# A change to a kernel

A Trainium2 kernel in raw Bass. Each change is traced through the code before it is run; then its result is given, and at the end why.

## The inputs

From the reference program:

~~~python
kernel_name = 'mk_prb_d1_jaxref_r8_040e68'
_drawn_inputs = setup_inputs
def setup_inputs(seed: int=0):
    np.random.seed(seed)
    _w = jnp.asarray
    def _L0_attn_setup():
        import jax, jax.numpy as jnp
        import numpy as np
        from jax import lax
        B, L, H = (2, 128, 256)
        E, N, TR, K = (512, 16, 128, 4)
        key = jax.random.key(seed)
        ks = jax.random.split(key, 10)
        s = lambda d: 1.0 / np.sqrt(d)
        return {'input_states': jax.random.normal(ks[0], (B, L, H), jnp.float32), 'W_in': jax.random.normal(ks[1], (H, 2 * E), jnp.float32) * s(H), 'conv_kernel': jax.random.normal(ks[2], (E, 1, K), jnp.float32) * s(K), 'conv_bias': jax.random.normal(ks[3], (E,), jnp.float32) * 0.01, 'W_x': jax.random.normal(ks[4], (E, TR + 2 * N), jnp.float32) * s(E), 'W_dt': jax.random.normal(ks[5], (TR, E), jnp.float32) * s(TR), 'b_dt': jax.random.normal(ks[6], (E,), jnp.float32) * 0.01, 'W_out': jax.random.normal(ks[7], (E, H), jnp.float32) * s(E), 'A_log': jax.random.uniform(ks[8], (E, N), jnp.float32, 0.0, 2.0), 'D': jax.random.normal(ks[9], (E,), jnp.float32)}
    _L0_attn_in = _L0_attn_setup()
    def _L0_ffn_setup():
        import jax, jax.numpy as jnp
        import numpy as np
        B, S, H, E, K, I = (2, 128, 256, 32, 8, 96)
        key = jax.random.key(seed)
        ks = jax.random.split(key, 5)
        scaled = lambda k, shp, fan: jax.random.normal(k, shp, jnp.float32) * fan ** (-0.5)
        return {'hidden_states': jax.random.normal(ks[0], (B, S, H), jnp.float32), 'router_w': scaled(ks[1], (E, H), H), 'w_gate': scaled(ks[2], (E, H, I), H), 'w_up': scaled(ks[3], (E, H, I), H), 'w_down': scaled(ks[4], (E, I, H), I)}
    _L0_ffn_in = _L0_ffn_setup()
    _d = {'L0_attn_input_states': _L0_attn_in['input_states'], 'L0_attn_W_in': _L0_attn_in['W_in'], 'L0_attn_conv_kernel': _L0_attn_in['conv_kernel'], 'L0_attn_conv_bias': _L0_attn_in['conv_bias'], 'L0_attn_W_x': _L0_attn_in['W_x'], 'L0_attn_W_dt': _L0_attn_in['W_dt'], 'L0_attn_b_dt': _L0_attn_in['b_dt'], 'L0_attn_W_out': _L0_attn_in['W_out'], 'L0_attn_A_log': _L0_attn_in['A_log'], 'L0_attn_D': _L0_attn_in['D'], 'L0_ffn_router_w': _L0_ffn_in['router_w'], 'L0_ffn_w_gate': _L0_ffn_in['w_gate'], 'L0_ffn_w_up': _L0_ffn_in['w_up'], 'L0_ffn_w_down': _L0_ffn_in['w_down']}
    _x0 = _d['L0_attn_input_states']
    _d['L0_attn_input_states'] = jax.random.normal(jax.random.fold_in(jax.random.key(seed), 1), (16, 256, 256), dtype=_x0.dtype)
    del _x0
    return _d
def setup_inputs(seed=0):
    import zlib
    import numpy as np
    out = dict(_drawn_inputs(seed))
    spreads = {}
    factors = {'L0_attn_conv_bias': 8.0, 'L0_attn_b_dt': 22.201}
    for name, (base, spread) in spreads.items():
        noise = np.random.default_rng([zlib.crc32(name.encode()), seed]).standard_normal(out[name].shape)
        drawn = base * np.exp(spread * noise) if base else spread * noise
        out[name] = jnp.asarray(drawn.astype(out[name].dtype))
    for name, factor in factors.items():
        out[name] = (out[name] * factor).astype(out[name].dtype)
    return out
~~~

## The kernel

This version passes the check below.

~~~python
from contextlib import ExitStack
import concourse.bass as bass
from concourse import mybir
F32 = mybir.dt.float32
F32R = mybir.dt.float32r
ALU = mybir.AluOpType
ACT = mybir.ActivationFunctionType
AX_X = mybir.AxisListType.X
P = 128
def build(nc, x_d, w_in_d, conv_k_d, conv_b_d, w_x_d, w_dt_d, b_dt_d, w_out_d, a_log_d, d_d,
          router_d, w_gate_d, w_up_d, w_down_d, out_d):
    BLOCKS, T, H = x_d.shape
    E, NS = a_log_d.shape
    TAPS = conv_k_d.shape[2]
    R = w_dt_d.shape[0]
    X, _, U = w_gate_d.shape
    TT, HT, ET = T // P, H // P, E // P
    UT = X * U // P
    PAIRS = UT // 2
    TOPK = 8
    assert (TT, HT, ET, R, NS) == (2, 2, 4, P, 16) and BLOCKS % 2 == 0 and UT == 24
    HALVES = [2, 2, 1, 0, 2, 2, 2, 2, 2, 1, 1, 1, 2, 1, 1, 2]
    AHEAD = 4
    assert HALVES[0] == 2 and len(HALVES) == NS and sum(HALVES) == 2 * PAIRS
    def halves(s):
        return range(sum(HALVES[:s]), sum(HALVES[:s + 1]))
    PAIR_AT = [s for p in range(PAIRS) for s in range(NS) if 2 * p + 1 in halves(s)]
    FRONT = ["xnT", "hid0", "hid1", "logits", "weightsT", "low", "dt0", "dt1", "C"]
    STEP = {"xnT": 1, "hid0": 2, "hid1": 3, "logits": 4, "weightsT": 8, "low": 9, "dt0": 10, "dt1": 11, "C": 12}
    TAP_STEP = (5, 6)
    GATE_STEP = (13, 14)
    BY_SCALAR = [name for name in FRONT if name not in ("xnT", "logits")]
    NF, NA = len(FRONT), len(BY_SCALAR)
    BCH = 2
    CHUNKS = NS // BCH
    RING = 3
    WGROUPS = 4
    def pieces(p):
        found = []
        for t in range(2):
            at = (2 * p + t) * P
            for e in range(at // U, (at + P - 1) // U + 1):
                found.append((t, max(e * U - at, 0), min((e + 1) * U - at, P), e))
        return found
    assert all(len(pieces(p)) == 4 for p in range(PAIRS)) and PAIRS % RING == 0
    with ExitStack() as ctx:
        def sb(name, shape, dtype=F32):
            return ctx.enter_context(nc.sbuf_tensor(name, shape, dtype))
        def pb(name, shape):
            return ctx.enter_context(nc.psum_tensor(name, shape, F32))
        def sem(name):
            return ctx.enter_context(nc.semaphore(name))
        w_gate = [sb(f"w_gate_{x}", [P, HT, UT * P], F32R) for x in ("hi", "lo")]
        w_up = [sb(f"w_up_{x}", [P, HT, UT * P], F32R) for x in ("hi", "lo")]
        w_in = [sb(f"w_in_{x}", [P, HT, 2 * E], F32R) for x in ("hi", "lo")]
        router = [sb(f"router_{x}", [P, HT, X], F32R) for x in ("hi", "lo")]
        w_x = sb("w_x", [P, ET, R + 2 * NS])
        w_dt = sb("w_dt", [P, E])
        w_out = sb("w_out", [P, ET, H])
        ident = sb("ident", [P, P])
        neg_a = sb("neg_a", [P, ET, NS])
        conv_k = sb("conv_k", [P, ET, TAPS])
        conv_b = sb("conv_b", [P, ET])
        b_dt = sb("b_dt", [P, ET])
        d_quarter = sb("d_quarter", [P, ET])
        x_in = sb("x_in", [P, TT, H])
        stats = sb("stats", [P, TT, 6])
        moments = sb("moments", [P, TT, 2])
        var_eps = sb("var_eps", [P, TT])
        minus_half = sb("minus_half", [P, TT])
        eps = sb("eps", [P, TT])
        rstd = sb("rstd", [P, TT])
        xnT = [sb(f"xnT_{x}", [P, 2, HT, T], F32R) for x in ("hi", "lo")]
        lmax = sb("lmax", [P, TT])
        logit = sb("logit", [P, TT, X])
        expl = sb("expl", [P, TT, X])
        top = sb("top", [P, TT, TOPK])
        rest = sb("rest", [P, TT, X])
        topsum = sb("topsum", [P, TT])
        inv = sb("inv", [P, TT])
        rw = logit
        low = sb("low", [P, T])
        rwT = low[0:X, :]
        bcT = sb("bcT", [2 * NS, T])
        c_tok = sb("c_tok", [P, 2, TT, 2 * NS])
        PAD = TAPS - 1
        u2p = sb("u2p", [P, 2, ET, PAD + T])
        hp = u2p
        u2 = u2p[:, :, :, PAD:]
        dt = sb("dt", [P, 2, ET, T])
        conv = dt
        du2 = sb("du2", [P, 2, ET, T])
        tmp = du2
        gate2 = sb("gate2", [P, ET, T])
        b_rep = sb("b_rep", [P, 2, BCH, T])
        rw_rep = sb("rw_rep", [P, RING, 2, T])
        w_down = sb("w_down", [P, RING, 2, H])
        decay = sb("decay", [P, 2, ET, T])
        state = sb("state", [P, 2, ET, T])
        acc = sb("acc", [P, TT, E])
        moe = sb("moe", [P, RING, 2, T])
        res = sb("res", [P, TT, H])
        staging = [x.rearrange("p a b -> p (a b)") for x in (dt[:, 1, :, :], du2[:, 1, :, :], gate2[:, :, :], w_out[:, :, :])]
        router_rows = acc[0:X, 0, 0:H]
        pair_ps = pb("pair_ps", [P, 2, 2, 2, T])
        turn_ps = pb("turn_ps", [P, TT, E])
        out_ps = pb("out_ps", [P, TT, H])
        front_ps = pb("front_ps", [P, 2, T])
        rw_dram = nc.dram_tensor("rw_dram", [2, X, T], F32).ap()
        b_dram = nc.dram_tensor("b_dram", [2, NS, T], F32).ap()
        w_small_loaded = sem("w_small_loaded")
        w_front_loaded = sem("w_front_loaded")
        w_late_loaded = sem("w_late_loaded")
        staged = [sem(f"staged{k}") for k in range(len(staging))]
        split_hi = sem("split_hi")
        split = [sem(f"split_by_{x}") for x in ("vector", "pool")]
        router_hi = sem("router_hi")
        zeroed = sem("zeroed")
        started = sem("started")
        ident_ready = sem("ident_ready")
        router_turned = sem("router_turned")
        router_ready = sem("router_ready")
        a_exp = sem("a_exp")
        a_ready = sem("a_ready")
        x_loaded = sem("x_loaded")
        stats_ready = sem("stats_ready")
        moments_ready = sem("moments_ready")
        var_ready = sem("var_ready")
        rstd_ready = sem("rstd_ready")
        xn_ready = sem("xn_ready")
        front_filled = sem("front_filled")
        front_read_a = sem("front_read_a")
        front_read_v = sem("front_read_v")
        lmax_ready = sem("lmax_ready")
        expl_ready = sem("expl_ready")
        top_ready = sem("top_ready")
        rw_step = sem("rw_step")
        rw_ready = sem("rw_ready")
        rw_stored = sem("rw_stored")
        b_stored = sem("b_stored")
        xnT_hi = sem("xnT_hi")
        gate_filled = sem("gate_filled")
        gate_tanh = sem("gate_tanh")
        gate_read = sem("gate_read")
        conv_step = sem("conv_step")
        conv_tanh = sem("conv_tanh")
        u2_ready = sem("u2_ready")
        z_ready = sem("z_ready")
        soft_step = sem("soft_step")
        dt_ready = sem("dt_ready")
        du_ready = sem("du_ready")
        b_loaded = [sem(f"b_loaded{c}") for c in range(2)]
        rw_loaded = [sem(f"rw_loaded{m}") for m in range(RING)]
        w_down_loaded = [sem(f"w_down_loaded{m}") for m in range(RING)]
        decay_ready = sem("decay_ready")
        b_ready = sem("b_ready")
        scanned = sem("scanned")
        turned = sem("turned")
        added = sem("added")
        pair_filled = sem("pair_filled")
        pair_tanh = sem("pair_tanh")
        pair_mul = sem("pair_mul")
        pair_ready = sem("pair_ready")
        pair_used = sem("pair_used")
        y_turned = sem("y_turned")
        y_step = sem("y_step")
        y_ready = sem("y_ready")
        out_filled = sem("out_filled")
        res_loaded = sem("res_loaded")
        res_ready = sem("res_ready")
        stored = sem("stored")
        def wait_alone(eng, signal, value):
            if not isinstance(value, int):
                eng.wait_ge(started, 1)
            eng.wait_ge(signal, value)
        splits = [(w_in[0][:, k, :], w_in[1][:, k, :], w_in_d[k * P:(k + 1) * P, :]) for k in range(HT)]
        es, us = X // WGROUPS, X // WGROUPS * U
        for g in range(WGROUPS):
            for dst, src in ((w_gate, w_gate_d), (w_up, w_up_d)):
                for k in range(HT):
                    splits.append((dst[0][:, k, g * us:(g + 1) * us], dst[1][:, k, g * us:(g + 1) * us],
                                   src[g * es:(g + 1) * es, k * P:(k + 1) * P, :].rearrange("e p i -> p e i")))
        PER_STEP = [2, 0, 2, 0, 2, 0, 2, 2, 2, 2] + [0] * (NS - 10)
        IN_MAIN = [4]
        assert sum(PER_STEP) + sum(IN_MAIN) == len(splits)
        SPLIT_AT = [range(sum(PER_STEP[:s]), sum(PER_STEP[:s + 1])) for s in range(NS)]
        MAIN_SPLIT_AT = [range(sum(PER_STEP) + sum(IN_MAIN[:s]), sum(PER_STEP) + sum(IN_MAIN[:s + 1])) for s in range(NS)]
        EARLY_PAIR_STEP = (8, 10)
        def staged_part(k):
            return staging[k % len(staging)][:, 0:splits[k][0].shape[1]]
        def split_lo(eng, k):
            hi, lo, _ = splits[k]
            eng.wait_ge(split_hi, k + 1)
            eng.tensor_tensor(lo, staged_part(k), hi.bitcast(F32), ALU.subtract).then_inc(split[k % 2], 1)
        def wait_split(eng, count):
            for by in split:
                eng.wait_ge(by, count // 2)
        def first_pair(i, p=0):
            return isinstance(i, int) and i == 0 and p == 0
        def filled(i, name):
            return i * NF + FRONT.index(name) + 1
        def read_a(i, name):
            return i * NA + BY_SCALAR.index(name) + 1
        def blocks(eng, body):
            body(0, 0, True, False)
            with eng.Fori(0, (BLOCKS - 2) // 2) as g:
                body(2 * g + 1, 1, False, False)
                body(2 * g + 2, 0, False, False)
            body(BLOCKS - 1, 1, False, True)
        block = ctx.enter_context(nc.Block())
        @block.sync
        def _(sp):
            def tokens(dram, i):
                one = dram[i, :, :] if isinstance(i, int) else dram[bass.ds(i, 1), :, :].rearrange("o t h -> (o t) h")
                return one.rearrange("(c p) h -> p c h", p=P)
            def load_x(i):
                sp.dma_start(x_in[:, :, :], tokens(x_d, i)).then_inc(x_loaded, 16)
            def load_rw(q, p):
                for t, lo, hi, e in pieces(p):
                    sp.dma_start(rw_rep[lo:hi, p % RING, t, :], rw_dram[q, e:e + 1, :].broadcast_to([hi - lo, T])).then_inc(rw_loaded[p % RING], 16)
            def load_down(p, tiles=(0, 1)):
                for t in tiles:
                    rows = w_down_d.rearrange("e i h -> (e i) h")[(2 * p + t) * P:(2 * p + t + 1) * P, :]
                    sp.dma_start(w_down[:, p % RING, t, :], rows).then_inc(w_down_loaded[p % RING], 16)
            load_x(0)
            sp.dma_start(router_rows, router_d).then_inc(w_small_loaded, 16)
            sp.dma_start(neg_a[:, :, :], a_log_d.rearrange("(c p) n -> p c n", p=P)).then_inc(w_small_loaded, 16)
            sp.dma_start(conv_k[:, :, :], conv_k_d.rearrange("(c p) o k -> p c (o k)", p=P)).then_inc(w_small_loaded, 16)
            for dst, src in ((conv_b, conv_b_d), (b_dt, b_dt_d), (d_quarter, d_d)):
                sp.dma_start(dst[:, :], src.rearrange("(c p) -> p c", p=P), allow_slow_non_contiguous=True).then_inc(w_small_loaded, 16)
            for k, (hi, lo, src) in enumerate(splits):
                m = k % len(staging)
                if k >= len(staging):
                    sp.wait_ge(split[k % 2], (k - len(staging)) // 2 + 1)
                dst = staged_part(k)
                if len(src.shape) == 3:
                    dst = dst.rearrange("p (e i) -> p e i", e=es)
                sp.dma_start(dst, src).then_inc(staged[m], 16)
                if k == 13:
                    sp.wait_ge(front_filled, 1)
                    load_x(1)
                    sp.wait_ge(rw_stored, 16)
                    for p in range(2):
                        load_rw(0, p)
                    for p in range(RING):
                        load_down(p)
                if k == 1:
                    sp.dma_start(w_x[:, :, :], w_x_d.rearrange("(k p) e -> p k e", p=P)).then_inc(w_front_loaded, 16)
                    sp.dma_start(w_dt[:, :], w_dt_d).then_inc(w_front_loaded, 16)
            wait_split(sp, len(splits))
            sp.dma_start(w_out[:, :, :], w_out_d.rearrange("(k p) h -> p k h", p=P)).then_inc(w_late_loaded, 16)
            def store(i):
                wait_alone(sp, res_ready, i + 1)
                sp.dma_start(tokens(out_d, i), res[:, :, :]).then_inc(stored, 16)
            def residual(i, first):
                if not first:
                    wait_alone(sp, stored, i * 16)
                sp.dma_start(res[:, :, :], tokens(x_d, i)).then_inc(res_loaded, 16)
            def main(i, q, first, last, ahead):
                for p in range(PAIRS):
                    if p + 2 < PAIRS or not last:
                        if not (first and p == 0):
                            sp.wait_ge(pair_ready, i * PAIRS + p)
                        load_rw(q if p + 2 < PAIRS else 1 - q, (p + 2) % PAIRS)
                    if p == 1 and ahead:
                        sp.wait_ge(front_filled, filled(i + 1, "xnT"))
                        load_x(i + 2)
                    if p == 3 and not first:
                        store(i - 1)
                    if p == 5:
                        residual(i, first)
                    if (p + 2 < PAIRS or not last) and not (first and p == 0):
                        sp.wait_ge(pair_used, i * PAIRS + p)
                        load_down((p + 2) % PAIRS, (0,))
                        if p == 9 and not last:
                            sp.wait_ge(rw_stored, (i + 2) * 16)
                        load_down((p + 2) % PAIRS, (1,))
            main(0, 0, True, False, True)
            with sp.Fori(0, (BLOCKS - 2) // 2 - 1) as g:
                main(2 * g + 1, 1, False, False, True)
                main(2 * g + 2, 0, False, False, True)
            main(BLOCKS - 3, 1, False, False, True)
            main(BLOCKS - 2, 0, False, False, False)
            main(BLOCKS - 1, 1, False, True, False)
            store(BLOCKS - 1)
            sp.wait_ge(stored, BLOCKS * 16)
            sp.wait_ge(rw_stored, BLOCKS * 16)
            sp.wait_ge(b_stored, BLOCKS * 16)
        @block.gpsimd
        def _(pool):
            pool.memset(minus_half[:, :], -0.5).then_inc(started, 1)
            pool.memset(eps[:, :], 1e-5).then_inc(started, 1)
            pool.memset(ident[:, :], 0.0).then_inc(zeroed, 1)
            pool.memset(hp[:, :, :, 0:PAD], 0.0).then_inc(zeroed, 1)
            pool.wait_ge(zeroed, 1)
            pool.affine_select(out=ident[:, :], in_=ident[:, :], compare_op=ALU.not_equal, fill=1.0, base=0,
                               pattern=[[-1, P]], channel_multiplier=1).then_inc(ident_ready, 1)
            def norm(i):
                pool.wait_ge(started, 2)
                pool.wait_ge(moments_ready, i + 1)
                pool.tensor_tensor(var_eps[:, :], moments[:, :, 1], eps[:, :], ALU.add).then_inc(var_ready, 1)
                pool.wait_ge(var_ready, i + 1)
                pool.tensor_tensor(rstd[:, :], var_eps[:, :], minus_half[:, :], ALU.pow).then_inc(rstd_ready, 1)
            def step_input(i, q):
                pool.wait_ge(dt_ready, i + 1)
                pool.tensor_tensor(du2[:, q, :, :], u2[:, q, :, :], dt[:, q, :, :], ALU.mult).then_inc(du_ready, 1)
            def state_input(i, q, n, m):
                if n == 0:
                    pool.wait_ge(du_ready, i + 1)
                if n % BCH == 0:
                    c = n // BCH
                    pool.wait_ge(b_loaded[c % 2], (i * (CHUNKS // 2) + c // 2 + 1) * 16)
                if not (isinstance(i, int) and i == 0 and n < 2):
                    pool.wait_ge(turned, i * NS + n - 1)
                pool.tensor_tensor(state[:, m, :, :], du2[:, q, :, :],
                                   b_rep[:, n // BCH % 2, n % BCH, :][:, None, :].broadcast_to([P, ET, T]), ALU.mult).then_inc(b_ready, 1)
            def weigh(i, p):
                pool.wait_ge(rw_loaded[p % RING], (i * (PAIRS // RING) + p // RING + 1) * 4 * 16)
                pool.wait_ge(pair_mul, i * PAIRS + p + 1)
                pool.tensor_tensor(moe[:, p % RING, :, :], moe[:, p % RING, :, :], rw_rep[:, p % RING, :, :], ALU.mult).then_inc(pair_ready, 1)
            def tap_1(i, q):
                pool.wait_ge(z_ready, i + 1)
                pool.tensor_tensor(conv[:, q, :, :], conv[:, q, :, :], tmp[:, q, :, :], ALU.add).then_inc(conv_step, 1)
            def gated(i, q):
                pool.wait_ge(y_ready, 2 * i + 1)
                pool.tensor_tensor(u2[:, q, :, :], u2[:, q, :, :], gate2[:, :, :], ALU.mult).then_inc(y_ready, 1)
            norm(0)
            for k in range(1, sum(PER_STEP), 2):
                split_lo(pool, k)
                if k == 3:
                    tap_1(0, 0)
            for p in range(2):
                weigh(0, p)
            step_input(0, 0)
            pool.memset(decay[:, :, :, 0:1], 0.0).then_inc(zeroed, 1)
            state_input(0, 0, 0, 0)
            def main(i, q, first, last):
                for s in range(NS):
                    if s == 1:
                        if not first:
                            weigh(i, 0)
                            gated(i - 1, 1 - q)
                    if s < NS - 1:
                        state_input(i, q, s + 1, (s + 1) % 2)
                    elif not last:
                        state_input(i + 1, 1 - q, 0, 0)
                    if not last and s == 0:
                        norm(i + 1)
                    if first:
                        for k in MAIN_SPLIT_AT[s][1::2]:
                            split_lo(pool, k)
                    if s > 1 and s - 1 in PAIR_AT and not (first and PAIR_AT.index(s - 1) < 2):
                        weigh(i, PAIR_AT.index(s - 1))
                    elif s == 0 and not first:
                        weigh(i - 1, PAIRS - 1)
                    if not last and s == 4:
                        tap_1(i + 1, 1 - q)
                    if not last and s == 14:
                        step_input(i + 1, 1 - q)
            blocks(pool, main)
            weigh(BLOCKS - 1, PAIRS - 1)
            gated(BLOCKS - 1, 1)
        @block.scalar
        def _(act):
            act.wait_ge(w_small_loaded, 6 * 16)
            act.activation(neg_a[:, :, :], neg_a[:, :, :], ACT.Exp).then_inc(a_exp, 1)
            act.wait_ge(router_turned, 1)
            act.activation(router[0][:, :, :], front_ps[:, 0, 0:HT * X].rearrange("p (k e) -> p k e", k=HT), ACT.Copy).then_inc(router_hi, 1)
            def load_b(q, c):
                src = b_dram[q, c * BCH:(c + 1) * BCH, :]
                act.dma_start(b_rep[:, c % 2, :, :], src[None, :, :].broadcast_to([P, BCH, T])).then_inc(b_loaded[c % 2], 16)
            def decays(i, q, n, m):
                if n == 0:
                    act.wait_ge(dt_ready, i + 1)
                if not (isinstance(i, int) and i == 0 and n < 2):
                    act.wait_ge(scanned, i * NS + n - 1)
                for e in range(ET):
                    last = act.activation(decay[:, m, e, 1:T], dt[:, q, e, 1:T], ACT.Exp, scale=neg_a[:, e, n:n + 1])
                last.then_inc(decay_ready, 1)
            def pair(i, p):
                act.wait_ge(pair_filled, i * PAIRS + p + 1)
                if not (isinstance(i, int) and i == 0 and p < RING):
                    act.wait_ge(pair_used, i * PAIRS + p - RING + 1)
                act.activation(moe[:, p % RING, :, :], pair_ps[:, p % 2, 0, :, :], ACT.Tanh, scale=0.5).then_inc(pair_tanh, 1)
            def front(name, i, q):
                act.wait_ge(front_filled, filled(i, name))
                if name == "xnT":
                    act.activation(xnT[0][:, q, :, :], front_ps[:, :, :], ACT.Copy).then_inc(xnT_hi, 1)
                elif name in ("hid0", "hid1"):
                    e = 2 * (name == "hid1")
                    if first_pair(i) and name == "hid0":
                        act.wait_ge(zeroed, 2)
                    act.activation(hp[:, q, e:e + 2, PAD:], front_ps[:, :, :], ACT.Copy).then_inc(front_read_a, 1)
                elif name == "weightsT":
                    act.activation(rwT, front_ps[0:X, 0, :], ACT.Copy).then_inc(front_read_a, 1)
                    act.wait_ge(front_read_a, read_a(i, name))
                    act.dma_start(rw_dram[q, :, :], rwT).then_inc(rw_stored, 16)
                elif name == "low":
                    act.wait_ge(rw_stored, (i + 1) * 16)
                    act.activation(low[:, :], front_ps[:, 0, :], ACT.Copy, scale=0.5)
                    if not first_pair(i):
                        act.wait_ge(b_stored, i * 16)
                    act.activation(bcT[:, :], front_ps[0:2 * NS, 1, :], ACT.Copy, scale=0.5).then_inc(front_read_a, 1)
                    act.wait_ge(front_read_a, read_a(i, name))
                    act.dma_start(b_dram[q, :, :], bcT[0:NS, :]).then_inc(b_stored, 16)
                elif name == "C":
                    act.activation(c_tok[:, q, :, :], front_ps[:, 0, 0:TT * 2 * NS].rearrange("p (t n) -> p t n", t=TT),
                                   ACT.Copy, scale=0.25).then_inc(front_read_a, 1)
                elif name in ("dt0", "dt1"):
                    e = 2 * (name == "dt1")
                    for j in range(2):
                        last = act.activation(conv[:, q, e + j, :], front_ps[:, j, :], ACT.Identity, bias=b_dt[:, e + j:e + j + 1])
                    last.then_inc(front_read_a, 1)
            def gate(i, half):
                act.wait_ge(gate_filled, 2 * i + half + 1)
                if half == 0 and not first_pair(i):
                    act.wait_ge(y_ready, 2 * i)
                act.activation(gate2[:, 2 * half:2 * half + 2, :], front_ps[:, :, :], ACT.Tanh, scale=0.5).then_inc(gate_tanh, 1)
            def router_exp(i):
                act.wait_ge(lmax_ready, i * 2 + 2)
                act.activation(expl[:, :, :], logit[:, :, :], ACT.Exp).then_inc(expl_ready, 1)
            def conv_first(i, q):
                act.wait_ge(front_read_a, read_a(i, "hid1"))
                for e in range(ET):
                    act.activation(tmp[:, q, e, :], hp[:, q, e, 1:1 + T], ACT.Copy, scale=conv_k[:, e, 1:2])
                for e in range(ET):
                    last = act.activation(conv[:, q, e, :], hp[:, q, e, 0:T], ACT.Identity, bias=conv_b[:, e:e + 1], scale=conv_k[:, e, 0:1])
                last.then_inc(z_ready, 1)
            def conv_silu(i, q):
                act.wait_ge(conv_step, i * 3 + 3)
                act.activation(tmp[:, q, :, :], conv[:, q, :, :], ACT.Tanh, scale=0.5).then_inc(conv_tanh, 1)
            def minus_abs_exp(i, q):
                act.wait_ge(front_read_a, read_a(i, "dt1"))
                act.activation(tmp[:, q, :, :], conv[:, q, :, :], ACT.Abs).then_inc(soft_step, 1)
                act.wait_ge(soft_step, 3 * i + 1)
                act.activation(tmp[:, q, :, :], tmp[:, q, :, :], ACT.Exp, scale=-1.0).then_inc(soft_step, 1)
            def softplus(i, q):
                act.wait_ge(soft_step, 3 * i + 2)
                act.activation(tmp[:, q, :, :], tmp[:, q, :, :], ACT.Ln, bias=1.0).then_inc(soft_step, 1)
            def split_part_hi(k):
                act.wait_ge(staged[k % len(staging)], (k // len(staging) + 1) * 16)
                act.activation(splits[k][0], staged_part(k), ACT.Copy).then_inc(split_hi, 1)
            def first_state(i, q):
                if not (isinstance(i, int) and i == 0):
                    act.wait_ge(y_turned, i)
                for c in range(TT):
                    act.wait_ge(turned, i * NS + 1)
                    last = act.activation(acc[:, c, :], turn_ps[:, c, :], ACT.Copy, scale=c_tok[:, q, c, NS:NS + 1])
                last.then_inc(added, 1)
            def front_at(s, i, q):
                if s == 12:
                    softplus(i, q)
                for name in FRONT:
                    if STEP[name] == s:
                        front(name, i, q)
                if s == 3:
                    conv_first(i, q)
                if s == 6:
                    router_exp(i)
                if s == 7:
                    conv_silu(i, q)
                if s == 11:
                    minus_abs_exp(i, q)
            for s in range(NS):
                front_at(s, 0, 0)
                for k in SPLIT_AT[s]:
                    split_part_hi(k)
                if s in EARLY_PAIR_STEP:
                    pair(0, EARLY_PAIR_STEP.index(s))
            act.wait_ge(b_stored, 16)
            for c in range(2):
                load_b(0, c)
            act.wait_ge(zeroed, 3)
            decays(0, 0, 0, 0)
            def main(i, q, first, last):
                for s in range(NS):
                    if s < NS - 1:
                        decays(i, q, s + 1, (s + 1) % 2)
                    elif not last:
                        decays(i + 1, 1 - q, 0, 0)
                    if s in PAIR_AT and not (first and PAIR_AT.index(s) < 2):
                        pair(i, PAIR_AT.index(s))
                    if s == 1:
                        first_state(i, q)
                    if first:
                        for k in MAIN_SPLIT_AT[s]:
                            split_part_hi(k)
                        if s == 3:
                            wait_split(act, len(splits))
                    if not last:
                        front_at(s, i + 1, 1 - q)
                    if s in GATE_STEP:
                        gate(i, GATE_STEP.index(s))
                    c = (s - 1) // BCH
                    if s % BCH == 1 and (c + 2 < CHUNKS or not last):
                        if c + 2 == CHUNKS:
                            wait_alone(act, b_stored, (i + 2) * 16)
                        act.wait_ge(b_ready, i * NS + (c + 1) * BCH)
                        load_b(q if c + 2 < CHUNKS else 1 - q, (c + 2) % CHUNKS)
            blocks(act, main)
        @block.vector
        def _(dve):
            dve.wait_ge(router_hi, 1)
            dve.tensor_tensor(router[1][:, :, :], front_ps[:, 0, 0:HT * X].rearrange("p (k e) -> p k e", k=HT),
                              router[0][:, :, :].bitcast(F32), ALU.subtract).then_inc(router_ready, 1)
            dve.wait_ge(a_exp, 1)
            dve.tensor_scalar(neg_a[:, :, :], neg_a[:, :, :], -1.0, None, ALU.mult).then_inc(a_ready, 1)
            dve.tensor_scalar(d_quarter[:, :], d_quarter[:, :], 0.25, None, ALU.mult).then_inc(a_ready, 1)
            def norm(i):
                dve.wait_ge(x_loaded, (i + 1) * 16)
                for c in range(TT):
                    last = dve.bn_stats(stats[:, c, :], x_in[:, c, :])
                last.then_inc(stats_ready, 1)
                wait_alone(dve, stats_ready, i + 1)
                for c in range(TT):
                    last = dve.bn_aggr(moments[:, c, :], stats[:, c, :])
                last.then_inc(moments_ready, 1)
            def normed(i):
                dve.wait_ge(rstd_ready, i + 1)
                for c in range(TT):
                    last = dve.tensor_scalar(x_in[:, c, :], x_in[:, c, :], moments[:, c, 0:1], rstd[:, c:c + 1],
                                             ALU.subtract, ALU.mult)
                last.then_inc(xn_ready, 1)
            def turned_lo(i, q):
                dve.wait_ge(xnT_hi, i + 1)
                dve.tensor_tensor(xnT[1][:, q, :, :], front_ps[:, :, :], xnT[0][:, q, :, :].bitcast(F32), ALU.subtract).then_inc(front_read_v, 1)
            def logits(i):
                ps = front_ps[:, 0, 0:TT * X].rearrange("p (t e) -> p t e", t=TT)
                dve.wait_ge(front_filled, filled(i, "logits"))
                dve.tensor_reduce(lmax[:, :], ps, AX_X, ALU.max).then_inc(lmax_ready, 1)
                dve.wait_ge(lmax_ready, 2 * i + 1)
                dve.tensor_tensor(logit[:, :, :], ps, lmax[:, :, None].broadcast_to([P, TT, X]), ALU.subtract).then_inc(lmax_ready, 1)
            def route(i):
                wait_alone(dve, expl_ready, i + 1)
                for c in range(TT):
                    last = dve.max(top[:, c, :], expl[:, c, :])
                last.then_inc(top_ready, 1)
                wait_alone(dve, top_ready, i + 1)
                for c in range(TT):
                    dve.match_replace(rest[:, c, :], top[:, c, :], expl[:, c, :], -1.0)
                dve.tensor_reduce(topsum[:, :], top[:, :, :], AX_X, ALU.add).then_inc(rw_step, 1)
                dve.wait_ge(rw_step, 3 * i + 1)
                dve.reciprocal(inv[:, :], topsum[:, :]).then_inc(rw_step, 1)
                dve.scalar_tensor_tensor(out=rest[:, :, :], in0=rest[:, :, :], scalar=0.0, in1=expl[:, :, :],
                                         op0=ALU.is_lt, op1=ALU.mult).then_inc(rw_step, 1)
                dve.wait_ge(rw_step, 3 * i + 3)
                if not (isinstance(i, int) and i == 0):
                    dve.wait_ge(front_filled, filled(i - 1, "weightsT"))
                dve.scalar_tensor_tensor(out=rw[:, :, :], in0=rest[:, :, :], scalar=0.5,
                                         in1=inv[:, :, None].broadcast_to([P, TT, X]), op0=ALU.mult, op1=ALU.mult).then_inc(rw_ready, 1)
            def gate(i, half):
                dve.wait_ge(gate_tanh, 2 * i + half + 1)
                g = gate2[:, 2 * half:2 * half + 2, :]
                dve.scalar_tensor_tensor(out=g, in0=g, scalar=1.0, in1=front_ps[:, :, :], op0=ALU.add, op1=ALU.mult).then_inc(gate_read, 1)
            def taps(i, q, k):
                dve.wait_ge(conv_step, 3 * i + k - 1)
                for e in range(ET):
                    last = dve.scalar_tensor_tensor(out=conv[:, q, e, :], in0=hp[:, q, e, k:k + T], scalar=conv_k[:, e, k:k + 1],
                                                    in1=conv[:, q, e, :], op0=ALU.mult, op1=ALU.add)
                last.then_inc(conv_step, 1)
            def silu(i, q):
                dve.wait_ge(conv_tanh, i + 1)
                dve.scalar_tensor_tensor(out=u2[:, q, :, :], in0=tmp[:, q, :, :], scalar=1.0, in1=conv[:, q, :, :],
                                         op0=ALU.add, op1=ALU.mult).then_inc(u2_ready, 1)
            def steps(i, q):
                dve.wait_ge(soft_step, 3 * i + 3)
                dve.scalar_tensor_tensor(out=dt[:, q, :, :], in0=conv[:, q, :, :], scalar=0.0, in1=tmp[:, q, :, :],
                                         op0=ALU.max, op1=ALU.add).then_inc(dt_ready, 1)
            def scan(i, n, m):
                dve.wait_ge(decay_ready, i * NS + n + 1)
                dve.wait_ge(b_ready, i * NS + n + 1)
                h = state[:, m, :, :].rearrange("p e t -> p (e t)")
                dve.tensor_tensor_scan(h, decay[:, m, :, :].rearrange("p e t -> p (e t)"), h, 0.0,
                                       ALU.mult, ALU.add).then_inc(scanned, 1)
            def add_state(i, q, n):
                for c in range(TT):
                    dve.wait_ge(turned, i * NS + n + 1)
                    scale = c_tok[:, q, c, NS + n:NS + n + 1]
                    dve.wait_ge(added, i * NS + n)
                    last = dve.scalar_tensor_tensor(out=acc[:, c, :], in0=turn_ps[:, c, :], scalar=scale,
                                                    in1=acc[:, c, :], op0=ALU.mult, op1=ALU.add)
                last.then_inc(added, 1)
            def pair(i, p):
                dve.wait_ge(pair_tanh, i * PAIRS + p + 1)
                m = moe[:, p % RING, :, :]
                dve.scalar_tensor_tensor(out=m, in0=m, scalar=1.0, in1=pair_ps[:, p % 2, 0, :, :],
                                         op0=ALU.add, op1=ALU.mult).then_inc(y_step, 1)
                dve.wait_ge(y_step, i * PAIRS + p + 1)
                dve.tensor_tensor(m, m, pair_ps[:, p % 2, 1, :, :], ALU.mult).then_inc(pair_mul, 1)
            def gated_sum(i, q):
                dve.wait_ge(y_turned, i + 1)
                for e in range(ET):
                    last = dve.scalar_tensor_tensor(out=u2[:, q, e, :], in0=u2[:, q, e, :], scalar=d_quarter[:, e:e + 1],
                                                    in1=turn_ps[:, e // 2, (e % 2) * T:(e % 2 + 1) * T], op0=ALU.mult, op1=ALU.add)
                last.then_inc(y_ready, 1)
            def total(i):
                dve.wait_ge(out_filled, i + 1)
                dve.wait_ge(res_loaded, (i + 1) * 16)
                dve.tensor_tensor(res[:, :, :], res[:, :, :], out_ps[:, :, :], ALU.add).then_inc(res_ready, 1)
            def front_at(s, i, q):
                if s == 0:
                    normed(i)
                if s == 1:
                    turned_lo(i, q)
                if s == 5:
                    logits(i)
                if s == 7:
                    route(i)
                if s in TAP_STEP:
                    taps(i, q, 2 + TAP_STEP.index(s))
                if s == 8:
                    silu(i, q)
                if s == 13:
                    steps(i, q)
            norm(0)
            for s in range(NS):
                front_at(s, 0, 0)
                for k in SPLIT_AT[s][0::2]:
                    split_lo(dve, k)
                if s in EARLY_PAIR_STEP:
                    pair(0, EARLY_PAIR_STEP.index(s))
            def main(i, q, first, last):
                for s in range(NS):
                    if s - 1 in GATE_STEP:
                        gate(i, GATE_STEP.index(s - 1))
                    if s == 1:
                        if not first:
                            pair(i, 0)
                            gated_sum(i - 1, 1 - q)
                    scan(i, s, s % 2)
                    if s == 0 and not last:
                        norm(i + 1)
                    if s > 1:
                        add_state(i, q, s - 1)
                    elif s == 0 and not first:
                        add_state(i - 1, 1 - q, NS - 1)
                    if s > 1 and s - 1 in PAIR_AT and not (first and PAIR_AT.index(s - 1) < 2):
                        pair(i, PAIR_AT.index(s - 1))
                    elif s == 0 and not first:
                        pair(i - 1, PAIRS - 1)
                    if not last:
                        front_at(s, i + 1, 1 - q)
                    if first:
                        for k in MAIN_SPLIT_AT[s][0::2]:
                            split_lo(dve, k)
                    if s == 2 and not first:
                        total(i - 1)
            blocks(dve, main)
            end = BLOCKS - 1
            pair(end, PAIRS - 1)
            add_state(end, 1, NS - 1)
            gated_sum(end, 1)
            total(end)
        @block.tensor
        def _(pe):
            pe.wait_ge(ident_ready, 1)
            pe.wait_ge(w_small_loaded, 6 * 16)
            for k in range(HT):
                last = pe.transpose(front_ps[:, 0, k * X:(k + 1) * X], router_rows[:, k * P:(k + 1) * P], ident[0:X, 0:X])
            last.then_inc(router_turned, 1)
            def split_product(out, w, x, start=True, stop=True):
                terms = [(k, a, b) for k in range(HT) for a, b in ((0, 0), (0, 1), (1, 0))]
                for at, (k, a, b) in enumerate(terms):
                    last = pe.matmul(out, w(a, k), x(b, k), start=(at == 0), stop=(at == len(terms) - 1))
                return last
            def front(name, i, q):
                if name == "xnT":
                    if first_pair(i):
                        pe.wait_ge(router_ready, 1)
                    elif not (isinstance(i, int) and i == 1):
                        pe.wait_ge(gate_read, 2 * (i - 1))
                    pe.wait_ge(xn_ready, i + 1)
                    for h in range(HT):
                        for c in range(TT):
                            last = pe.transpose(front_ps[:, h, c * P:(c + 1) * P], x_in[:, c, h * P:(h + 1) * P], ident[:, :])
                elif name == "logits":
                    pe.wait_ge(front_read_a, read_a(i, "hid1"))
                    for c in range(TT):
                        last = split_product(front_ps[:, 0, c * X:(c + 1) * X], lambda a, k: xnT[a][:, q, k, c * P:(c + 1) * P],
                                             lambda b, k: router[b][:, k, :])
                elif name in ("hid0", "hid1"):
                    if name == "hid0":
                        pe.wait_ge(front_read_v, i + 1)
                        if first_pair(i):
                            wait_split(pe, HT)
                    else:
                        pe.wait_ge(front_read_a, read_a(i, "hid0"))
                    for j in range(2):
                        m = 2 * (name == "hid1") + j
                        last = split_product(front_ps[:, j, :], lambda a, k: w_in[a][:, k, m * P:(m + 1) * P],
                                             lambda b, k: xnT[b][:, q, k, :])
                elif name == "weightsT":
                    pe.wait_ge(rw_ready, i + 1)
                    for c in range(TT):
                        last = pe.transpose(front_ps[0:X, 0, c * P:(c + 1) * P], rw[:, c, :], ident[:, :])
                elif name == "low":
                    pe.wait_ge(front_read_a, read_a(i, "weightsT"))
                    if first_pair(i):
                        pe.wait_ge(w_front_loaded, 2 * 16)
                    pe.wait_ge(u2_ready, i + 1)
                    for e in range(ET):
                        last = pe.matmul(front_ps[:, 0, :], w_x[:, e, 0:R], u2[:, q, e, :], start=(e == 0), stop=(e == ET - 1))
                    for e in range(ET):
                        last = pe.matmul(front_ps[0:2 * NS, 1, :], w_x[:, e, R:R + 2 * NS], u2[:, q, e, :],
                                         start=(e == 0), stop=(e == ET - 1))
                elif name == "C":
                    pe.wait_ge(front_read_a, read_a(i, "dt1"))
                    for c in range(TT):
                        last = pe.matmul(front_ps[:, 0, c * 2 * NS:(c + 1) * 2 * NS], bcT[:, c * P:(c + 1) * P],
                                         ident[0:2 * NS, 0:2 * NS], start=True, stop=True)
                elif name in ("dt0", "dt1"):
                    pe.wait_ge(front_read_a, read_a(i, "low" if name == "dt0" else "dt0"))
                    for j in range(2):
                        m = 2 * (name == "dt1") + j
                        last = pe.matmul(front_ps[:, j, :], w_dt[:, m * P:(m + 1) * P], low[:, :], start=True, stop=True)
                last.then_inc(front_filled, 1)
            def gate(i, q, half, last):
                if half == 0:
                    if not last:
                        pe.wait_ge(front_read_a, read_a(i + 1, "C"))
                    else:
                        pe.wait_ge(gate_read, 2 * i)
                else:
                    pe.wait_ge(gate_read, 2 * i + 1)
                for j in range(2):
                    m = ET + 2 * half + j
                    done = split_product(front_ps[:, j, :], lambda a, k: w_in[a][:, k, m * P:(m + 1) * P],
                                         lambda b, k: xnT[b][:, q, k, :])
                done.then_inc(gate_filled, 1)
            def turn(i, n, m):
                pe.wait_ge(scanned, i * NS + n + 1)
                if n > 0:
                    pe.wait_ge(added, i * NS + n)
                elif not (isinstance(i, int) and i == 0):
                    pe.wait_ge(y_ready, 2 * i - 1)
                for c in range(TT):
                    for e in range(ET):
                        last = pe.transpose(turn_ps[:, c, e * P:(e + 1) * P], state[:, m, e, c * P:(c + 1) * P], ident[:, :])
                last.then_inc(turned, 1)
            def turn_y(i):
                pe.wait_ge(added, (i + 1) * NS)
                for e in range(ET):
                    for c in range(TT):
                        at = (e % 2) * T + c * P
                        last = pe.transpose(turn_ps[:, e // 2, at:at + P], acc[:, c, e * P:(e + 1) * P], ident[:, :])
                last.then_inc(y_turned, 1)
            def pair_in(i, q, p, which):
                if isinstance(i, int) and i == 0:
                    group = (2 * p + 1) * WGROUPS // UT
                    wait_split(pe, HT + (group + 1) * 2 * HT)
                if which == 0 and not (isinstance(i, int) and i == 0 and p < 2):
                    pe.wait_ge(pair_mul, i * PAIRS + p - 1)
                for j in range(2):
                    t = 2 * p + j
                    last = split_product(pair_ps[:, p % 2, which, j, :], lambda a, k: (w_gate, w_up)[which][a][:, k, t * P:(t + 1) * P],
                                         lambda b, k: xnT[b][:, q, k, :])
                if which == 1:
                    last.then_inc(pair_filled, 1)
            def pair_out(i, p):
                pe.wait_ge(w_down_loaded[p % RING], (i * (PAIRS // RING) + p // RING + 1) * 2 * 16)
                pe.wait_ge(pair_ready, i * PAIRS + p + 1)
                if p == 0 and not first_pair(i):
                    pe.wait_ge(res_ready, i)
                for j in range(2):
                    for c in range(TT):
                        last = pe.matmul(out_ps[:, c, :], moe[:, p % RING, j, c * P:(c + 1) * P], w_down[:, p % RING, j, :],
                                         start=(p == 0 and j == 0 and c == 0), stop=False, skip_group_check=True)
                last.then_inc(pair_used, 1)
            def project_y(i, q):
                if isinstance(i, int) and i == 0:
                    pe.wait_ge(w_late_loaded, 16)
                pe.wait_ge(y_ready, 2 * i + 2)
                for e in range(ET):
                    for c in range(TT):
                        last = pe.matmul(out_ps[:, c, :], u2[:, q, e, c * P:(c + 1) * P], w_out[:, e, :],
                                         start=False, stop=(e == ET - 1), skip_group_check=True)
                last.then_inc(out_filled, 1)
            for name in FRONT:
                front(name, 0, 0)
                for h in {"logits": (0, 1), "low": (2,), "dt0": (3,), "C": range(4, 2 * AHEAD)}.get(name, ()):
                    pair_in(0, 0, h // 2, h % 2)
            def main(i, q, first, last):
                for s in range(NS):
                    if s == 0 and not first:
                        turn(i - 1, NS - 1, 1)
                    if s > 2:
                        turn(i, s - 1, (s - 1) % 2)
                    for h in halves(s):
                        p, which = h // 2, h % 2
                        if not (first and p < AHEAD):
                            pair_in(i, q, p, which)
                        if which == 1 and p >= 2:
                            pair_out(i, p - 2)
                        elif which == 1 and not first:
                            pair_out(i - 1, PAIRS - 2 + p)
                        if s == 1 and h == min(halves(1)) and not first:
                            turn_y(i - 1)
                    if s in (1, 2):
                        turn(i, s - 1, (s - 1) % 2)
                    if s == 2 and not first:
                        project_y(i - 1, 1 - q)
                    for name in FRONT:
                        if not last and STEP[name] == s:
                            front(name, i + 1, 1 - q)
                    if s in GATE_STEP:
                        gate(i, q, GATE_STEP.index(s), last)
            blocks(pe, main)
            end = BLOCKS - 1
            turn(end, NS - 1, 1)
            pair_out(end, PAIRS - 2)
            pair_out(end, PAIRS - 1)
            turn_y(end)
            project_y(end, 1)
_INS = ['L0_attn_input_states', 'L0_attn_W_in', 'L0_attn_conv_kernel', 'L0_attn_conv_bias', 'L0_attn_W_x',
        'L0_attn_W_dt', 'L0_attn_b_dt', 'L0_attn_W_out', 'L0_attn_A_log', 'L0_attn_D', 'L0_ffn_router_w',
        'L0_ffn_w_gate', 'L0_ffn_w_up', 'L0_ffn_w_down']
def kernel(**inputs):
    import numpy as _np
    import concourse.bacc as _bacc
    from concourse import mybir as _mybir
    from concourse.bass_utils import run_bass_kernel_spmd as _run
    nc = _bacc.Bacc("TRN2", target_bir_lowering=False, num_devices=1)
    arrays, args = {}, []
    for name in _INS:
        a = _np.ascontiguousarray(inputs[name])
        arrays[f"in_{name}_dram"] = a
        args.append(nc.dram_tensor(f"in_{name}_dram", a.shape, _mybir.dt.from_np(a.dtype), kind="ExternalInput").ap())
    shape = inputs['L0_attn_input_states'].shape
    args.append(nc.dram_tensor("out_0_dram", shape, _mybir.dt.float32, kind="ExternalOutput").ap())
    build(nc, *args)
    r = _run(nc, [arrays], core_ids=[0])
    return r.results[0]["out_0_dram"]
~~~

## The check

Each version is built for the chip and then run in the instruction-level simulator with its race detector on. The run must end, and the outputs must be finite and agree with the reference within bounds. A version can fail by a data race, a semaphore race, a deadlock, NaN or inf, wrong values, a read of memory that it has not written, or a refusal by the build. The simulator fills memory that was never written with NaN and refuses most reads of bytes that still belong to an earlier tile. The race detector takes semaphore waits and drains, with what follows from them, as order. Queue order serves between TensorE's matmuls and transposes, except in the row-tile case below; on another engine it does not order a compute instruction's write after an earlier compute instruction's read, whatever the distance. It also counts as data races, when nothing orders them, two engines on one PSUM bank and 32-partition quadrant, reads included; two matmuls from different row tiles of one tiling mode into one bank and quadrant; and two Pool instructions in which different Q7 cores both read or both write the same 16 partitions, the cores being counted from each operand's start partition. A wait on an engine's compute instruction covers its earlier compute instructions. Most reads of SBUF or PSUM bytes last written under another tensor's name are refused, padding included.

## Change 1, to the kernel above

~~~diff
--- before.py
+++ after.py
@@ -20,11 +20,13 @@
     TOPK = 8
     assert (TT, HT, ET, R, NS) == (2, 2, 4, P, 16) and BLOCKS % 2 == 0 and UT == 24
     HALVES = [2, 2, 1, 0, 2, 2, 2, 2, 2, 1, 1, 1, 2, 1, 1, 2]
-    AHEAD = 4
+    AHEAD, EARLY = 4, 2
     assert HALVES[0] == 2 and len(HALVES) == NS and sum(HALVES) == 2 * PAIRS
     def halves(s):
         return range(sum(HALVES[:s]), sum(HALVES[:s + 1]))
     PAIR_AT = [s for p in range(PAIRS) for s in range(NS) if 2 * p + 1 in halves(s)]
+    def pairs_at(s, first):
+        return [p for p in [PAIR_AT.index(s) + (EARLY if first else 0)] if p < PAIRS] if s in PAIR_AT else []
     FRONT = ["xnT", "hid0", "hid1", "logits", "weightsT", "low", "dt0", "dt1", "C"]
     STEP = {"xnT": 1, "hid0": 2, "hid1": 3, "logits": 4, "weightsT": 8, "low": 9, "dt0": 10, "dt1": 11, "C": 12}
     TAP_STEP = (5, 6)
@@ -349,9 +351,10 @@
                     if first:
                         for k in MAIN_SPLIT_AT[s][1::2]:
                             split_lo(pool, k)
-                    if s > 1 and s - 1 in PAIR_AT and not (first and PAIR_AT.index(s - 1) < 2):
-                        weigh(i, PAIR_AT.index(s - 1))
-                    elif s == 0 and not first:
+                    for p in pairs_at(s - 1, first):
+                        if s > 1 or first:
+                            weigh(i, p)
+                    if s == 0 and not first:
                         weigh(i - 1, PAIRS - 1)
                     if not last and s == 4:
                         tap_1(i + 1, 1 - q)
@@ -478,8 +481,8 @@
                         decays(i, q, s + 1, (s + 1) % 2)
                     elif not last:
                         decays(i + 1, 1 - q, 0, 0)
-                    if s in PAIR_AT and not (first and PAIR_AT.index(s) < 2):
-                        pair(i, PAIR_AT.index(s))
+                    for p in pairs_at(s, first):
+                        pair(i, p)
                     if s == 1:
                         first_state(i, q)
                     if first:
@@ -634,9 +637,10 @@
                         add_state(i, q, s - 1)
                     elif s == 0 and not first:
                         add_state(i - 1, 1 - q, NS - 1)
-                    if s > 1 and s - 1 in PAIR_AT and not (first and PAIR_AT.index(s - 1) < 2):
-                        pair(i, PAIR_AT.index(s - 1))
-                    elif s == 0 and not first:
+                    for p in pairs_at(s - 1, first):
+                        if s > 1 or first:
+                            pair(i, p)
+                    if s == 0 and not first:
                         pair(i - 1, PAIRS - 1)
                     if not last:
                         front_at(s, i + 1, 1 - q)
@@ -786,10 +790,10 @@
                     if s > 2:
                         turn(i, s - 1, (s - 1) % 2)
                     for h in halves(s):
-                        p, which = h // 2, h % 2
-                        if not (first and p < AHEAD):
+                        p, which = h // 2 + (EARLY if first else 0), h % 2
+                        if p < PAIRS and not (first and p < AHEAD):
                             pair_in(i, q, p, which)
-                        if which == 1 and p >= 2:
+                        if which == 1 and 2 <= p < PAIRS:
                             pair_out(i, p - 2)
                         elif which == 1 and not first:
                             pair_out(i - 1, PAIRS - 2 + p)
~~~

### Trace

1. The hunks in order.
   - Constants: `AHEAD, EARLY = 4, 2`, and a helper `pairs_at(s, first)` that returns the pair index for step s, raised by 2 in the first block and dropped at 12 or above.
   - Pool: the `weigh` schedule. Touches `moe`, `rw_rep`, `rw_loaded`, `pair_mul`, `pair_ready`.
   - Scalar: the `pair` schedule. Touches `pair_ps`, `moe`, `pair_filled`, `pair_used`, `pair_tanh`.
   - Vector: the `pair` schedule. Touches `moe`, `pair_ps`, `y_step`, `pair_mul`.
   - Tensor: p shifted by 2 in the first block, with `pair_in` and `pair_out` guarded by `p < PAIRS`. Touches `pair_ps`, `out_ps`, `pair_used`.
   - No buffer, shape or semaphore is added.

2. The schedule by hand. Cumulative `HALVES` gives s0: 0,1; s1: 2,3; s2: 4; s4: 5,6; s5: 7,8; s6: 9,10; s7: 11,12; s8: 13,14; s9: 15; s10: 16; s11: 17; s12: 18,19; s13: 20; s14: 21; s15: 22,23. So `PAIR_AT` = [0,1,4,5,6,7,8,9,11,12,14,15]. In the first block `pairs_at` gives s0→2, s1→3, s4→4, s5→5, s6→6, s7→7, s8→8, s9→9, s11→10, s12→11. Steps 14 and 15 give 12 and 13, which are dropped. For later blocks the map is the old one, with pair 11 at s15.

3. Do the first trips deadlock?
   - Scalar s0: `pair(0, 2)` needs `pair_filled` 3, which the tensor prologue gives after "C". Since p < RING there is no `pair_used` wait. Then `split_part_hi` 14..17 runs.
   - Vector s0 runs `split_lo` 14 and 16; Pool s0 runs 15 and 17. Both come before the new pair-2 work at s1.
   - Sync passes `wait_split(sp, 18)`, then its main p=0 issues `load_rw(0, 2)`, so `rw_loaded[2]` reaches 64 for `weigh(0, 2)` at Pool s1.
   - Scalar s1: `pair(0, 3)` needs `pair_used` 1, given by tensor s0's `pair_out(0, 0)`.

   No cycle appears.

4. Middle of the first block, tensor queue. At s2, h=4 gives p=4, which=0, so `pair_in` waits `pair_mul` 3. Vector s1 gives it after `scan(0, 1)`, which needs no turn later than the tensor queue's position. At s4, h=5 completes pair 4 and calls `pair_out(0, 2)`, with `pair_ready` 3 from Pool s1. `wait_split` for p=4 is 2 + 2·4 = 10 and for pair 9 is 18; the splits are all done by main s0. Sync p=9 waits `pair_used` 9, given by `pair_out(0, 8)` at s11, then `rw_stored` 32, given by Scalar s8. That closes too.

5. End of the first block, tensor queue. Pair 11 is filled at s12 (h=18,19), and `pair_out(0, 9)` follows. At s14, h=21 gives p=12: `2 <= p < PAIRS` is false and `not first` is false, so nothing happens. s15 is the same with p=13. Block 1 then runs `pair_out(i - 1, PAIRS - 2 + p)` with p=0,1, that is pairs 10 and 11 of block 0. Each pair is put out exactly once here.

6. Does Scalar compute each pair once? `pair(0, 11)` runs at s12 and no carried pair exists in its next block. `pair_tanh` ends block 0 at 12. The count holds.

7. Does Vector compute each pair once? Its test is `for p in pairs_at(s - 1, first)`. At s=13 of block 0 this is `pairs_at(12, True)` = [11], so `pair(0, 11)` runs and `pair_mul` and `y_step` both reach 12. Block 1 is then the first trip of `body(2 * g + 1, 1, False, False)`, with `first` False. At s=0 it reaches `if s == 0 and not first: pair(i - 1, PAIRS - 1)`, which is `pair(0, 11)` again. In the earlier schedule pair 11 sat at step 15 and was left to this carry. Now it runs twice, and nothing makes the carry depend on the previous block having been first.

8. Pool, the same question. `weigh(0, 11)` runs at s=13 of block 0, bringing `pair_ready` to 12. At s=0 of block 1, `weigh(i - 1, PAIRS - 1)` runs it again, bringing `pair_ready` to 13.

9. Does some wait keep the second Vector run harmless? It waits `pair_tanh` 12, already met. Its first instruction rewrites `moe[:, 2, :, :]` as (m+1) times the gate and raises `y_step` to 13. The second instruction, `dve.tensor_tensor(m, m, ...)`, waits `y_step >= 0·12 + 11 + 1 = 12`, which block 0 already met. So its read of `moe` slot 2 has no wait on the instruction that just wrote it. The Trainium skill's VectorE page says the DRAIN between two Vector instructions does not make a same-engine read-after-write safe, and the check takes only waits and drains as order. Nothing stands between the two except that stale wait.

10. Against other engines. The tensor queue's `pair_out(0, 11)` in block 1, s1 waits `pair_ready` 12, met by the first `weigh`; it reads `moe` slot 2 while the repeated Vector write has no order to it. The second `weigh` waits `pair_mul` 12, also already met, so it reads and writes the same slot beside the second Vector run. `pair_in(1, ·, 1, 0)` waits `pair_mul >= 12`, already met, so it may write `pair_ps[:, 1]` while the repeat still reads those banks.

11. Other outcomes. The repeated work leaves `pair_mul`, `y_step` and `pair_ready` one too high for all later blocks, so later waits pass early instead of blocking: no hang follows. Pair 11 of block 0 could also come out multiplied twice. Each of those counters is raised by one engine, so no mixed increments arise. No shape or operand is illegal and no space changes.

12. Weighing. The duplicate of pair 11 is certain on every schedule, and its first consequence is the unordered read-after-write on `moe` slot 2 at block 1, step 0, followed by races with Pool and with tensor reads and writes. Wrong values would come only later. The forecast is a data race.

Verdict before the run: it fails with a data race (chance of passing: 3 in 100).

### Result

The version failed with a data race.

~~~text
RaceCondition: Single-core race (core 0)
READ(moe) without proper synchronization with prior op WRITE(moe) which is DVE instruction #144, but this READ is only synchronized with DVE instructions through #139.
Prior Instruction I-2793 : DVE TensorScalarPtr wait:S[pair_tanh]>=R[DVE_tmp_2790] out=[dt.float32@moe_set+1024:[[1536, 128], [1, 512]]] in=[dt.float32@moe_set+1024:[[1536, 128], [1, 512]], 1, dt.float32@pair_ps_set+1024:[[2048, 128], [1, 512]]] op0=AluOpType.add reverse0=False op1=AluOpType.mult reverse1=False apply_transpose=False is_tensor_scalar_addr=False is_scalar_tensor_tensor=True is_tensor_tensor_scan=False negate_second_output=False  update:S[y_step]++1
Current Instruction I-2795 : DVE TensorTensor wait:S[y_step]>=R[DVE_tmp_2790] out=[dt.float32@moe_set+1024:[[1536, 128], [1, 512]]] in=[dt.float32@moe_set+1024:[[1536, 128], [1, 512]], dt.float32@pair_ps_set+1536:[[2048, 128], [1, 512]]] op=AluOpType.mult  update:S[pair_mul]++1
~~~

## Trying a fix

Steps 7 and 9 found it: I-2793 and I-2795 are the repeated `pair(0, 11)`; `moe_set+1024` is slot 2, `pair_ps_set+1024` parity 1. `y_step` 12 covers only through #139, not #144. Pair 11 needs one owner; the loop-shared carry keeps it, in Pool too (step 8).

~~~diff
--- before.py
+++ after.py
@@ -353,5 +353,5 @@
                             split_lo(pool, k)
                     for p in pairs_at(s - 1, first):
-                        if s > 1 or first:
+                        if p < PAIRS - 1 and (s > 1 or first):
                             weigh(i, p)
                     if s == 0 and not first:
@@ -639,5 +639,5 @@
                         add_state(i - 1, 1 - q, NS - 1)
                     for p in pairs_at(s - 1, first):
-                        if s > 1 or first:
+                        if p < PAIRS - 1 and (s > 1 or first):
                             pair(i, p)
                     if s == 0 and not first:
~~~

Vector and Pool leave pair 11 to the next block, so `y_step`, `pair_mul` and `pair_ready` reach 12 once. Later blocks never meet pair 11 in those loops. The new risk is a deadlock at the boundary, but `pair_in(1, ...)` for pair 0 needs only `pair_mul` 11, and `pair_out(0, 10)` only `pair_ready` 11, both given in block 0. A second fault in the shifted first block remains possible, though its waits close by hand. Chance of passing: 91 in 100.

The patched version passed the check.

The run confirms one run of pair 11 per block; the patched version was not run on a chip. It cures the fault and gives up the early pair 11 on Vector and Pool; neither hunk was tested alone.

"`y_step` 12 covers only through #139" is wrong: counted out, it covers #126; #139 is `norm`'s last `bn_stats`, covered by `stats_ready`. "only `pair_ready` 11" omits `w_down_loaded`.

## Why change 1 failed

The rule is that a Vector read of bytes that an earlier Vector instruction wrote needs a wait or a drain that covers that write, directly or through other waits. It comes from the check, and the Trainium skill's VectorE page supports it for consecutive Vector instructions, as these two are. Before the change pair 11 sat at step 15, which `s - 1` never reaches, so the carry alone ran it.

A chip can be harmed too (not run): the read can be stale, and the code multiplies pair 11's slot a second time.

The trace in hindsight. Step 7 decided it, by setting `pair(0, 11)` at s=13 against the unconditional carry at s=0 of block 1. Step 9 then gave the instruction pair of the message, through the `y_step` wait that was already met. Both steps hold.

Pool's duplicate in step 8 and the races in step 10 are further faults of the same cause, which the message does not show (not run). The patched version has neither, as its guards remove the repeat. Its pass also bears out steps 3 and 4, which found no deadlock.

To carry over. When a schedule is shifted for one block only, list for each engine every call of the last item, including the one carried into the next block. A second call leaves its count-based waits already met.
